# A change to a kernel

A Trainium2 kernel in raw Bass. Each change is traced through the code before it is run; then its result is given, and at the end why.

## The inputs

From the reference program:

~~~python
kernel_name = 'mk_prb_d2_jaxref_r8_e28b7a'
~~~

The reference program's inputs, by name, type and shape:

~~~text
L0_attn_tokens: float32 [4, 1024, 128]
L0_attn_wq: float32 [8, 128, 64]
L0_attn_wk: float32 [8, 128, 64]
L0_attn_wv: float32 [8, 128, 64]
L0_attn_wo: float32 [8, 64, 128]
L0_attn_w_lr: float32 [128, 2]
L0_attn_w_target: float32 [128, 128]
L0_attn_w_gates: float32 [128, 8]
L0_attn_rms_w: float32 [128]
L0_ffn_W_r: float32 [128, 128]
L0_ffn_W_k: float32 [128, 128]
L0_ffn_W_v: float32 [128, 128]
L0_ffn_mu_r: float32 [128]
L0_ffn_mu_k: float32 [128]
L1_attn_W_in: float32 [128, 384]
L1_attn_W_ctrl: float32 [128, 136]
L1_attn_b_ctrl: float32 [136]
L1_attn_w_q: float32 [128, 1, 4]
L1_attn_w_k: float32 [128, 1, 4]
L1_attn_w_v: float32 [128, 1, 4]
L1_attn_W_out: float32 [128, 128]
L1_attn_b_out: float32 [128]
L1_attn_ramp_logit: float32 [128]
L1_ffn_w1: float32 [512, 128]
L1_ffn_b1: float32 [512]
L1_ffn_w2: float32 [128, 512]
L1_ffn_b2: float32 [128]
~~~

## The kernel

This version passes the check below. Parts that the changes do not touch are left out, as marked.

~~~python
from contextlib import ExitStack
import concourse.bass as bass
from concourse import mybir
ALU = mybir.AluOpType
ACT = mybir.ActivationFunctionType
AX = mybir.AxisListType
F32 = mybir.dt.float32
BF16 = mybir.dt.bfloat16
ds = bass.ds
P = 128
EPS_LN = 1e-5
EPS_RMS = 1.1920928955078125e-07
MASKED = -1e30
Z_MIN = -44.0
def build(nc, A, out):
    B, N, D = A["L0_attn_tokens"].shape
    H, _, E = A["L0_attn_wq"].shape
    NT = N // P
    TILES = B * NT
    QUADS = TILES // 4
    PAIRS = H // 2
    STEPS = B * PAIRS
    UNITS = 2 * NT
# ... lines 24 to 30 left out
    FT = A["L1_ffn_w1"].shape[0] // P
    assert E1 == SUB == 32 and B == 4 and NB == 4
    x_dram = A["L0_attn_tokens"].rearrange("b (t p) d -> p (b t) d", p=P)
    out_dram = out.rearrange("b (t p) d -> p (b t) d", p=P)
    with ExitStack() as ctx:
        def sb(name, shape, dt=F32):
            return ctx.enter_context(nc.sbuf_tensor(name, shape, dt))
        sems = {}
        shared = {}
        for family, steps in {
            "conv": [f"conv{i}_{k}" for k in (2, 1, 0) for i in range(3)] + [f"conv{i}_done" for i in range(3)],
            "join": ["T2_raw", "T0_ready", "Z0_ready", "Tx0_ready"]
            + [f"{x}{k}_ready" for k in (1, 2, 3) for x in ("Z", "T", "Tx")] + ["Z4_ready", "Tx4_ready"],
            "state": ["St0_ready", "St1_ready", "St2_ready", "St3_ready"],
            "norm": ["sq_ready", "ss_raw", "ss_ready", "rn_a", "rn_b", "rn_ready"],
            "control": ["ctl_raw", "ctl_ready", "al_ready"],
            "read": ["rd_ready", "rsq_ready", "rss_raw", "rss_ready", "rrs_a", "rrs_b", "rrs_ready", "rdn_ready"],
            "qkv_done": [f"qkv{i}_done" for i in range(3)],
            "ffn_done": [f"ffn{t}_done" for t in range(FT)],
            "tok_turned": [f"tok{i}_turned" for i in range(3)],
            "join_products": [f"{x}{k}_done" for k in range(4) for x in ("Y", "ZY")],
            "AS_done": [f"AS{q}_done" for q in range(NB)],
            "qkv_ready": [f"qkv{i}_ready" for i in range(3)],
            "sigmoid": ["sg_e", "sg_l", "sg_ready"],
            "ce": [f"ce{i}_{x}" for x in ("e", "l", "s") for i in range(3)],
            "silu": [f"silu{i}_ready" for i in range(3)],
            "h_ready": [f"h{t}_ready" for t in range(FT)],
            "Bx_ready": [f"Bx{k}_ready" for k in range(4)],
# ... lines 59 to 64 stand in the diff
                shared[step] = (family, len(steps), i)
        def count(name, s):
            _, per, i = shared.get(name, (name, 1, 0))
            return s * per + (i + 1)
        def S(name):
            name = shared.get(name, (name,))[0]
            if name not in sems:
                sems[name] = ctx.enter_context(nc.semaphore(name))
            return sems[name]
        ps_all = ctx.enter_context(nc.psum_tensor("ps_all", [P, 8, 512], F32))
        def bank(i, n=1):
            return ps_all[:, i, :] if n == 1 else ps_all[:, i:i + n, :].rearrange("p b n -> p (b n)")
        X = sb("X", [P, TILES, D])
        stats = sb("stats", [P, TILES, 6])
        mean = sb("mean", [P, TILES])
        var = sb("var", [P, TILES])
        ve = sb("ve", [P, TILES])
        rstd = sb("rstd", [P, TILES])
        rms2 = sb("rms2", [P, TILES])
        rrms = sb("rrms", [P, TILES])
        ident = sb("ident", [P, P])
        identb = sb("identb", [P, P], BF16)
        causal = sb("causal", [P, P], BF16)
        w_in = sb("w_in", [P, 3 * D])
        w_ctrl = sb("w_ctrl", [P, CT])
        w_out = sb("w_out", [P, D])
        b_ctrl = sb("b_ctrl", [P, CT])
        b_out_sb = sb("b_out", [P, D])
# ... lines 93 to 95 left out
        conv_w = sb("conv_w", [P, 3, 4])
        w1T = sb("w1T", [P, FT * P])
        w2T = sb("w2T", [P, FT, D])
        masks = sb("masks", [P, 2 * P + NB + 8 * SUB])
        upto = masks[:, 0:P]
        beyond = masks[:, P:2 * P]
        in_block = masks[:, 2 * P:2 * P + NB]
        compact = masks[:, 2 * P + NB:].rearrange("p (k j) -> p k j", j=SUB)
        eye, below, upto_c = compact[:, 0, :], compact[:, 1, :], compact[:, 2, :]
        merge = compact[:, 3:8, :]
        persistent = sb
        l0 = ExitStack()
        def sb(name, shape, dt=F32):
            return l0.enter_context(nc.sbuf_tensor(name, shape, dt))
        wv_sb = sb("wv_sb", [P, H, E])
        wg_sb = sb("wg_sb", [P, H])
        rms_w = sb("rms_w", [P, 1])
        wqk = sb("wqk", [P, 2, 2 * E])
        wo_sb = sb("wo_sb", [P, PAIRS, D])
        w3 = sb("w3", [P, 3, D])
        w3T = sb("w3T", [P, 3, D])
        mu = sb("mu", [P, 4])
        TT = sb("TT", [P, B * N])
        V = sb("V", [P, TILES, H * E])
        G = sb("G", [P, TILES, H])
        Pbuf = sb("Pbuf", [P, 4, N])
        PT = sb("PT", [P, 2, N])
        Qp = sb("Qp", [P, 2, N])
# ... lines 124 to 129 stand in the diff
        rs = sb("rs", [P, UNITS])
        rinv = sb("rinv", [P, UNITS])
        gs = sb("gs", [P, 4, 2])
        xn = Pbuf[:, 0, 0:512].rearrange("p (t d) -> p t d", t=4)
        tn = Pbuf[:, 0, 512:1024].rearrange("p (t d) -> p t d", t=4)
        xT = sb("xT", [P, 2, 1 + 512])
        tS = sb("tS", [P, 2, 512])
        xr = Pbuf[:, 1, 512:1024]
        xk = Pbuf[:, 2, 0:512]
        tmr = Pbuf[:, 2, 512:1024]
        tmk = Pbuf[:, 3, 0:512]
        kr = Pbuf[:, 3, 512:1024]
        ka = PT[:, 0, 0:512]
        er = PT[:, 0, 512:1024]
        fo = PT[:, 1, 512:1024]
        eg = sb("eg", [P, 2, 32])
        w12 = sb("w12", [P, 2, 512])
        w12s = sb("w12s", [P, 2, 512])
        alpha = sb("alpha", [P, FT + 1])
        l0.close()
        sb = persistent
        xn1 = sb("xn1", [P, B, D])
        x1T = sb("x1T", [P, 512])
        qkv_in = sb("qkv_in", [P, 3, B, 3 + P])
        cy = sb("cy", [P, 3, B, P])
        ce = sb("ce", [P, 3, B, P])
        tok = sb("tok", [P, 3, B, D])
        sq = sb("sq", [P, 2, B, D])
# ... lines 158 to 211 left out
        def _(sp):
            for b in range(B):
                sp.dma_start(X[:, b * NT:(b + 1) * NT, :], x_dram[:, b * NT:(b + 1) * NT, :]).then_inc(S("x_loaded"), 16)
# ... lines 215 to 223 left out
                sp.dma_start(dst[:, :], A["L1_attn_" + name]).then_inc(S("l1_loaded"), 16)
            for name, dst in (("L1_attn_b_ctrl", b_ctrl), ("L1_attn_b_out", b_out_sb), ("L1_attn_ramp_logit", ramp),
                              ("L1_ffn_b2", b2row)):
                sp.dma_start(dst[:, :], A[name].partition_broadcast(P)).then_inc(S("l1_loaded"), 16)
            sp.dma_start(masks[:, :], A["masks"]).then_inc(S("l1_loaded"), 16)
            for t in range(FT):
                sp.dma_start(b1col[:, t:t + 1], A["L1_ffn_b1"][t * P:(t + 1) * P].rearrange("(p a) -> p a", a=1)).then_inc(S("l1_loaded"), 16)
            for i, name in enumerate(("w_q", "w_k", "w_v")):
                sp.dma_start(conv_w[:, i, :], A["L1_attn_" + name].rearrange("d a k -> d (a k)")).then_inc(S("l1_loaded"), 16)
            sp.dma_start(w12[:, 0, :].rearrange("p (t d) -> p t d", t=FT),
                         A["L1_ffn_w1"].rearrange("(t p) d -> p t d", p=P)).then_inc(S("w12_loaded"), 16)
            sp.dma_start(w12[:, 1, :], A["L1_ffn_w2"]).then_inc(S("w12_loaded"), 16)
            def load_qk(p):
                sp.dma_start(wqk[:, 0, :].rearrange("d (h e) -> d h e", h=2),
                             A["L0_attn_wq"][ds(p * 2, 2)].rearrange("h d e -> d h e")).then_inc(S("wqk_loaded"), 16)
                sp.dma_start(wqk[:, 1, :].rearrange("d (h e) -> d h e", h=2),
                             A["L0_attn_wk"][ds(p * 2, 2)].rearrange("h d e -> d h e")).then_inc(S("wqk_loaded"), 16)
            load_qk(0)
            with sp.Fori(0, STEPS) as n:
                nxt = sp.snap(((n + 1) % PAIRS))
                sp.wait_ge(S("proj_done"), n + 1)
                load_qk(nxt)
            sp.wait_ge(S("wqk_loaded"), 32 * (STEPS + 1))
            with sp.Fori(0, NT) as s:
                sp.wait_ge(S("res_ready"), s + 1)
                sp.dma_start(out_dram.rearrange("p (g t) d -> p g t d", g=B)[:, :, ds(s, 1), :].rearrange("p g a d -> p g (a d)"),
                             res[:, :, :]).then_inc(S("stored"), 16)
            sp.wait_ge(S("stored"), 16 * (NT + 1))
# ... lines 252 to 257 stand in the diff
            g.wait_ge(S("ident_zero"), 2)
            g.affine_select(out=ident[:, :], in_=ident[:, :], compare_op=ALU.not_equal, fill=1.0,
                            base=0, pattern=[[-1, P]], channel_multiplier=1).then_inc(S("ident_set"), 1)
            g.affine_select(out=causal[:, :], in_=causal[:, :], compare_op=ALU.is_ge, fill=MASKED,
                            base=0, pattern=[[-1, P]], channel_multiplier=1).then_inc(S("causal_set"), 1)
            g.wait_ge(S("ident_set"), 1)
            g.tensor_copy(identb[:, :], ident[:, :]).then_inc(S("causal_set"), 1)
            g.wait_ge(S("mu_loaded"), 32)
            for c in (0, 2):
                g.tensor_scalar(mu[:, c + 1:c + 2], mu[:, c:c + 1], -1.0, 1.0, ALU.mult, ALU.add).then_inc(S("mu_set"), 1)
            g.wait_ge(S("mu_set"), 2)
            def shift(i, qd):
                g.wait_ge(S("xT_ready"), i + 1)
                g.tensor_tensor(tmr, xT[:, qd, 0:512], mu[:, 1:2].to_broadcast([P, 512]), ALU.mult)
                g.tensor_tensor(tmk, xT[:, qd, 0:512], mu[:, 3:4].to_broadcast([P, 512]), ALU.mult).then_inc(S("shift_ready"), 1)
                g.wait_ge(S("tS_ready"), i + 1)
                g.tensor_copy(TT[:, ds(i * 512, 512)], tS[:, qd, :]).then_inc(S("TT_ready"), 1)
            def group(i, qd, ahead=True):
                g.wait_ge(S("kr_ready"), i + 1)
                g.tensor_tensor(ka, kr, kr, ALU.mult).then_inc(S("ka_ready"), 1)
                if ahead:
                    shift(i + 1, 1 - qd)
            shift(0, 0)
            with g.Fori(0, B - 1) as b:
                group(b * 2, 0)
                group(b * 2 + 1, 1)
            group(QUADS - 2, 0)
            group(QUADS - 1, 1, False)
            g.wait_ge(S("sign_ready"), 3)
            g.wait_ge(S("alpha_ready"), 2)
            for t in range(FT):
                g.tensor_tensor(w12s[:, 0, t * D:(t + 1) * D], w12s[:, 0, t * D:(t + 1) * D],
                                alpha[:, t:t + 1].to_broadcast([P, D]), ALU.mult)
            g.tensor_tensor(w12s[:, 1, :], w12s[:, 1, :], alpha[:, FT:FT + 1].to_broadcast([P, FT * P]),
                            ALU.mult).then_inc(S("bin_step"), 1)
            g.wait_ge(S("bin_step"), 1)
# ... lines 294 to 299 stand in the diff
            g.memset(ones[:, :], 1.0)
            g.memset(qkv_in[:, :, :, :], 0.0)
            g.memset(la_wide[:, :], 0.0).then_inc(S("l1_zero"), 1)
            g.memset(St[:, :, :, :], 0.0)
            g.memset(res[:, :, :], 0.0).then_inc(S("stored"), 16)
            g.memset(Bx[:, 0, :, :], 0.0)
            g.memset(Tx[:, :, :], 0.0)
            g.memset(Bx[:, 1, :, :], 0.0)
            g.memset(Px[:, :, :], 0.0)
            g.memset(Ax[:, :, :, :], 0.0)
            g.memset(gam_t[:, :, :], 0.0).then_inc(S("l1_zero"), 1)
            g.wait_ge(S("l1_zero"), 1)
            def tt(out, a, b, op, done=None):
                ins = g.tensor_tensor(out, a, b, op)
                if done:
                    ins.then_inc(S(done), 1)
            def over(ap, shape, at):
                return ap.unsqueeze(at).to_broadcast(shape)
            G3 = [P, GH, SUB]
            G4 = [P, B, H1, SUB]
            def front_gates(s, p):
                for i in range(3):
                    g.wait_ge(S(f"ce{i}_s"), count(f"ce{i}_s", s))
                    tt(cy[:, i, :, :], cy[:, i, :, :], ce[:, i, :, :], ALU.mult, f"silu{i}_ready")
                bt = sg[:, :, H1:2 * H1]
                tt(gam_b[:, :, :].rearrange("p (g h) j -> p g h j", g=B), over(bt, G4, 3),
                   below.unsqueeze(1).unsqueeze(1).to_broadcast(G4), ALU.mult, "bm_ready")
                tt(ogr[:, p, :, :], sg[:, :, 2 * H1:], over(ramp[:, :], [P, B, D], 1), ALU.mult, "ogr_ready")
                g.wait_ge(S("tok_ready"), count("tok_ready", s))
# ... lines 329 to 331 left out
                tt(laG[:, :, :], over(la.rearrange("p g h -> p (g h)"), G3, 2), over(below, G3, 1), ALU.mult, "laG_ready")
                tt(laX[:, :, :].rearrange("p g (h e) -> p g h e", h=H1), over(la, G4, 3),
                   ones[:, :].unsqueeze(1).unsqueeze(1).to_broadcast(G4), ALU.mult, "laX_ready")
            def front_decays(s, p):
                bt = sg[:, :, H1:2 * H1]
                g.wait_ge(S("gam_ready"), count("gam_ready", s))
                g.wait_ge(S("bm_ready"), count("bm_ready", s))
                tt(gam_m[:, :, :], gam[:, :, :], over(upto_c, G3, 1), ALU.mult, "gam_m_ready")
                tt(gam_b[:, :, :], gam_b[:, :, :], gam[:, :, :], ALU.mult, "gam_b_ready")
# ... lines 341 to 346 left out
                tt(Rv[:, p, :, SUB:], kn, over(bD[:, :], G3, 2), ALU.mult, "Rv_ready")
                tt(Qd[:, p, :, :], qn, over(dec[:, p, 0:16], G3, 2), ALU.mult, "Qd_ready")
# ... lines 349 to 358 left out
            with g.Fori(0, NT // 2 - 1) as i:
                front(i * 2 + 1, 1)
                front(i * 2 + 2, 0)
            front(NT - 1, 1)
        @block.scalar
        def _(act):
            act.wait_ge(S("w3_turned"), 1)
            act.activation(w3T[:, :, :], bank(0)[:, 0:384].rearrange("p (i d) -> p i d", i=3), ACT.Copy).then_inc(S("w3T_ready"), 1)
# ... lines 367 to 371 left out
            def first_root(y, x, t, nth):
                act.wait_ge(S("root_in"), nth)
                act.activation(t, x, ACT.Ln).then_inc(S("root_log"), 1)
                act.wait_ge(S("root_log"), nth)
# ... lines 376 to 379 left out
            def turned_x(i, qd):
                act.wait_ge(S("xn_turned"), i + 1)
                if qd == 1:
                    act.wait_ge(S("xT_ready"), i)
                    act.activation(xT[:, 1, 0:1], xT[:, 0, 512:513], ACT.Copy)
                act.activation(xT[:, qd, 1:513], bank(0), ACT.Copy).then_inc(S("xT_ready"), 1)
            def group(i, qd, ahead=True):
                def values(k):
                    act.wait_ge(S("v_done"), i * 4 + (k * 2 + 1))
                    act.activation(V[:, ds(i * 4 + k * 2, 1), :].rearrange("p a n -> p (a n)"),
                                   bank(6), ACT.Copy).then_inc(S("V_even"), 1)
                act.wait_ge(S("k_done"), i + 1)
                act.activation(kr, bank(2), ACT.Relu).then_inc(S("kr_ready"), 1)
                act.wait_ge(S("z_ready"), i * 2 + 1)
                act.activation(eg[:, qd, :], eg[:, qd, :], ACT.Exp, scale=-1.0).then_inc(S("z_exp"), 1)
                act.wait_ge(S("z_ready"), i * 2 + 2)
                act.activation(er, er, ACT.Exp, scale=-1.0).then_inc(S("z_exp"), 1)
                if ahead:
                    turned_x(i + 1, 1 - qd)
                values(0)
                act.wait_ge(S("z_exp"), i * 2 + 2)
                act.activation(eg[:, qd, :], eg[:, qd, :], ACT.Ln, bias=1.0).then_inc(S("z_log"), 1)
                act.activation(er, er, ACT.Ln, bias=1.0).then_inc(S("z_log"), 1)
                values(1)
                act.wait_ge(S("z_log"), i * 2 + 2)
                act.activation(er, er, ACT.Exp, scale=-1.0).then_inc(S("z_sigmoid"), 1)
                act.activation(eg[:, qd, :], eg[:, qd, :], ACT.Exp, scale=-1.0).then_inc(S("z_sigmoid"), 1)
            turned_x(0, 0)
            with act.Fori(0, B - 1) as b:
                group(b * 2, 0)
                group(b * 2 + 1, 1)
# ... lines 411 to 417 stand in the diff
            qk_evac(1)
            with act.Fori(0, STEPS) as n:
                for k in range(UNITS + 2):
                    if k < UNITS:
                        W = (k // 2 + 1) * P
                        if k >= 4:
                            act.wait_ge(S("PT_turned"), n * UNITS + (k - 3))
                        act.wait_ge(S("max_ready"), n * UNITS + (k + 1))
                        act.activation(Pbuf[:, k % 4, 0:W], bank(2 * (k % 2), 2)[:, 0:W], ACT.Exp,
                                       bias=nb[:, k:k + 1], accum_out=rs[:, k:k + 1]).then_inc(S("exp_done"), 1)
                    if k >= 2 and (k - 2) // 2 >= 4:
                        u = k - 2
                        W = (u // 2 + 1) * P
                        act.wait_ge(S("PT_turned"), n * UNITS + (u + 1))
                        act.wait_ge(S("pv_done"), n * UNITS + (u - 1))
                        act.activation(PT[:, u % 2, 512:W], bank(5)[:, 0:W - 512], ACT.Copy).then_inc(S("PT_hi"), 1)
                    if k in (10, UNITS + 1):
                        half = int(k != 10)
# ... lines 436 to 441 stand in the diff
            def cp(s, out, src, done, after=None, func=ACT.Copy, **kw):
                if after:
                    act.wait_ge(S(after), count(after, s))
                ins = act.activation(out, src, func, **kw)
                if done:
                    ins.then_inc(S(done), 1)
            def spread(s, dst, src, done, after):
                act.wait_ge(S(after), count(after, s))
                for q in range(NB):
                    r = slice(q * SUB, (q + 1) * SUB)
                    ins = act.activation(dst[r, :, q * SUB:(q + 1) * SUB], src[r, :, :], ACT.Copy)
                ins.then_inc(S(done), 1)
            def f_x1T(s):
                cp(s, x1T[:, :], bank(0), "x1T_ready", "xn1_turned")
                act.activation(qkv_in[:, :, :, 0:3].rearrange("p i g k -> p (i g) k"),
                               qkv_in[:, :, :, P:P + 3].rearrange("p i g k -> p (i g) k"), ACT.Copy).then_inc(S("halo_ready"), 1)
            def f_qkv(s):
                act.wait_ge(S("halo_ready"), count("halo_ready", s))
                for i in range(3):
                    act.wait_ge(S(f"qkv{i}_done"), count(f"qkv{i}_done", s))
                    act.activation(cy[:, i, :, :], bank(1 + i).rearrange("p (g t) -> p g t", g=B), ACT.Copy,
                                   scale=conv_w[:, i, 3:4])
                    act.activation(qkv_in[:, i, :, 3:], bank(1 + i).rearrange("p (g t) -> p g t", g=B),
                                   ACT.Copy).then_inc(S(f"qkv{i}_ready"), 1)
            def f_sigmoid_e(s):
                cp(s, sg[:, :, :], ctl[:, :, :], "sg_e", "ctl_ready", ACT.Exp, scale=-1.0)
                for i in range(3):
                    cp(s, ce[:, i, :, :], ce[:, i, :, :], f"ce{i}_e", f"conv{i}_done", ACT.Exp, scale=-1.0)
# ... lines 470 to 500 left out
            def b_maps(s):
                act.wait_ge(S("Ac_ready"), count("Ac_ready", s))
                for h in range(H1):
                    r = slice(h * E1, (h + 1) * E1)
                    ins = act.activation(Ax[r, :, :, h * E1:(h + 1) * E1].rearrange("p q g e -> p (q g) e"),
                                         Ac[r, :, :, :].rearrange("p q g e -> p (q g) e"), ACT.Copy)
# ... lines 507 to 551 left out
            with act.Fori(0, NT // 2 - 1) as i:
                round_of(i * 2, 0, True)
                round_of(i * 2 + 1, 1, True)
            round_of(NT - 2, 0, True)
            round_of(NT - 1, 1, False)
        @block.tensor
        def _(pe):
# ... lines 559 to 596 left out
                    if t >= 2:
                        pe.wait_ge(S("V_odd" if t % 2 else "V_even"), i * 2 + 1)
                    pe.matmul(bank(6 + t % 2), tS[:, qd, t * P:(t + 1) * P],
                              wv_sb[:, :, :].rearrange("p h e -> p (h e)"), start=True, stop=True).then_inc(S("v_done"), 1)
                pe.wait_ge(S("ka_ready"), i + 1)
                for t in range(4):
                    ins = pe.matmul(bank(4)[:, t * P:(t + 1) * P], ka[:, t * P:(t + 1) * P], w3T[:, 2, :],
                                    start=True, stop=True)
                ins.then_inc(S("v2_done"), 1)
                if ahead:
                    gates(i + 1, 1 - qd)
            turn(0)
            gates(0, 0)
            with pe.Fori(0, B - 1) as b:
                group(b * 2, 0)
                group(b * 2 + 1, 1)
            group(QUADS - 2, 0)
            group(QUADS - 1, 1, False)
            def project(i, c_first):
                b_next = i // PAIRS
                for c in range(2):
                    ins = pe.matmul(bank(2 * c_first + c), wqk[:, c_first, :],
                                    TT[:, ds(b_next * N + c * 512, 512)], start=True, stop=True)
                return ins
            pe.wait_ge(S("V_even"), TILES // 2)
            pe.wait_ge(S("V_odd"), TILES // 2)
            pe.wait_ge(S("TT_ready"), QUADS)
            pe.wait_ge(S("x_ffn"), QUADS)
# ... lines 625 to 634 stand in the diff
                for k in range(UNITS + 3):
                    if k < UNITS:
                        ib, hh = divmod(k, 2)
                        if k == 0:
                            pe.wait_ge(S("qk_act"), n + 1)
                            pe.wait_ge(S("qk_dve"), n + 1)
                        if k >= 2:
                            pe.wait_ge(S("exp_done"), n * UNITS + (k - 1))
                        for c in range(ib // 4 + 1):
                            w = min(512, (ib + 1) * P - c * 512)
                            last = c == ib // 4
                            ins = pe.matmul(bank(2 * (k % 2) + c)[:, 0:w], Qp[:, hh, ib * P:(ib + 1) * P],
                                            K[:, c * 512:c * 512 + w], start=True, stop=not last)
                        d0 = (ib % 4) * P
# ... lines 649 to 663 stand in the diff
                        pe.wait_ge(S("exp_done"), n * UNITS + (u + 1))
                        for j in range(u // 2 + 1):
# ... lines 666 to 671 stand in the diff
                        half = int(k != 10)
                        pe.wait_ge(S("Sx_ready"), n * 2 + (half + 1))
                        if half:
                            pe.wait_ge(S("OT_ready"), n * 2 + 1)
                        for t in range(4):
                            ins = pe.transpose(bank(7 - half)[:, t * P:(t + 1) * P],
                                               Sx[:, t, :, :].rearrange("p h e -> p (h e)"), ident[:, :])
                        ins.then_inc(S("R_turned"), 1)
                    if 3 <= k:
                        u = k - 3
                        ib, hh = divmod(u, 2)
# ... lines 683 to 688 stand in the diff
                        if u >= 8:
                            pe.wait_ge(S("PT_hi"), n * 8 + (u - 7))
                        for j in range(ib + 1):
                            ins = pe.matmul(bank(6 + ib // 4)[64 * hh:64 * hh + 64, (ib % 4) * P:(ib % 4 + 1) * P],
# ... lines 693 to 702 stand in the diff
            pe.wait_ge(S("bin_ready"), 1)
            pe.wait_ge(S("qk_act"), STEPS + 1)
            pe.wait_ge(S("qk_dve"), STEPS + 1)
            for i in range(2):
                for t in range(FT):
                    ins = pe.transpose(bank(i)[:, t * P:(t + 1) * P], w12[:, i, t * P:(t + 1) * P], ident[:, :])
            ins.then_inc(S("bin_done"), 1)
            pe.wait_ge(S("l1_loaded"), 16 * 15)
            pe.wait_ge(S("bin_turned"), 2)
            pe.wait_ge(S("l1_zero"), 1)
            def wait(s, *names):
                for name in names:
                    pe.wait_ge(S(name), count(name, s))
            def wait_small(s, *names):
                pe.wait_ge(S("l1_zero"), 1)
                wait(s, *names)
            def f_xn(s):
                wait(s, "xn1_ready")
                for g in range(B):
                    ins = pe.transpose(bank(0)[:, g * P:(g + 1) * P], xn1[:, g, :], ident[:, :])
                ins.then_inc(S("xn1_turned"), 1)
            def f_qkv(s):
                wait(s, "x1T_ready")
                for i in range(3):
                    pe.matmul(bank(1 + i), w_in[:, i * D:(i + 1) * D], x1T[:, :], start=True, stop=True).then_inc(S(f"qkv{i}_done"), 1)
            def f_control(s):
                wait(s, "qkv0_ready")
                for g in range(B):
# ... lines 731 to 738 left out
            def f_decay(s):
                wait(s, "laG_ready", "tok_ready")
# ... lines 741 to 743 left out
                wait(s, "laX_ready")
# ... lines 745 to 797 left out
            def b_w(s, p):
                wait(s, "Tx4_ready", "Rv_ready")
# ... lines 800 to 897 left out
            with pe.Fori(0, NT // 2 - 1) as i:
                round_of(i * 2, 0, True)
                round_of(i * 2 + 1, 1, True)
            round_of(NT - 2, 0, True)
            round_of(NT - 1, 1, False)
        @block.vector
        def _(v):
            def row_moments(name, raw="stats_raw"):
                even, odd = stats[:, :, 1], stats[:, :, 4]
                v.wait_ge(S(raw), B)
                v.tensor_tensor(mean[:, :], even, odd, ALU.add).then_inc(S(name), 1)
                v.tensor_tensor(ve[:, :], even, odd, ALU.subtract).then_inc(S(name), 1)
                v.tensor_tensor(rms2[:, :], stats[:, :, 2], stats[:, :, 5], ALU.add).then_inc(S(name), 1)
# ... lines 911 to 914 left out
                v.scalar_tensor_tensor(var[:, :], rms2[:, :], 1.0 / D, ve[:, :], ALU.mult, ALU.add).then_inc(S("stats_done"), 1)
            def tile_stats(q, name):
                for t in range(NT):
                    ins = v.bn_stats(stats[:, ds(q * NT + t, 1), :].rearrange("p a s -> p (a s)"),
                                     X[:, ds(q * NT + t, 1), :].rearrange("p a d -> p (a d)"))
                ins.then_inc(S(name), 1)
            def refine_root(y, x, t, nth):
                v.wait_ge(S("root_exp"), nth)
                v.tensor_tensor(t, y, y, ALU.mult).then_inc(S("root_step"), 1)
                v.wait_ge(S("root_step"), nth * 3 - 2)
                v.scalar_tensor_tensor(t, t, -0.5, x, ALU.mult, ALU.mult).then_inc(S("root_step"), 1)
                v.wait_ge(S("root_step"), nth * 3 - 1)
                v.scalar_tensor_tensor(y, t, 1.5, y, ALU.add, ALU.mult).then_inc(S("root_step"), 1)
                v.wait_ge(S("root_step"), nth * 3)
            v.wait_ge(S("x_loaded"), 16 * B)
            with v.Fori(0, B) as q:
# ... lines 931 to 933 left out
            v.tensor_scalar(ve[:, :], var[:, :], EPS_LN, None, ALU.add).then_inc(S("root_in"), 1)
# ... lines 935 to 939 left out
            v.tensor_scalar(ve[:, :], ve[:, :], EPS_RMS, None, ALU.add).then_inc(S("root_in"), 1)
# ... lines 941 to 943 left out
            def normalise(i):
                for t in range(4):
                    ins = v.tensor_scalar(xn[:, t, :], X[:, ds(i * 4 + t, 1), :].rearrange("p a d -> p (a d)"),
                                          mean[:, ds(i * 4 + t, 1)], rstd[:, ds(i * 4 + t, 1)],
# ... lines 948 to 950 left out
                for t in range(4):
                    ins = v.tensor_scalar(tn[:, t, :], xn[:, t, :], rrms[:, ds(i * 4 + t, 1)], None, ALU.mult)
# ... lines 953 to 956 left out
            def values(i, k):
                v.wait_ge(S("v_done"), i * 4 + (k * 2 + 2))
                v.tensor_copy(V[:, ds(i * 4 + (k * 2 + 1), 1), :].rearrange("p a n -> p (a n)"),
                              bank(7)).then_inc(S("V_odd"), 1)
            def mixed(i, qd):
                v.wait_ge(S("shift_ready"), i + 1)
                v.scalar_tensor_tensor(xr, xT[:, qd, 1:513], mu[:, 0:1], tmr, ALU.mult, ALU.add)
                v.scalar_tensor_tensor(xk, xT[:, qd, 1:513], mu[:, 2:3], tmk, ALU.mult, ALU.add).then_inc(S("xrk_ready"), 1)
            def group(i, qd, ahead=True):
# ... lines 966 to 981 left out
                v.tensor_tensor(X[:, ds(i * 4, 4), :], X[:, ds(i * 4, 4), :], fo.rearrange("p (t d) -> p t d", t=4),
                                ALU.add).then_inc(S("x_ffn"), 1)
                v.wait_ge(S("z_sigmoid"), i * 2 + 2)
                v.tensor_scalar(G[:, ds(i * 4, 4), :], eg[:, qd, :].rearrange("p (t h) -> p t h", t=4), 1.0, None,
# ... lines 986 to 989 left out
            with v.Fori(0, B - 1) as b:
                group(b * 2, 0)
                group(b * 2 + 1, 1)
            group(QUADS - 2, 0)
            group(QUADS - 1, 1, False)
            v.wait_ge(S("w12_loaded"), 32)
            v.tensor_reduce(alpha[:, 0:FT], w12[:, 0, :].rearrange("p (t d) -> p t d", t=FT), AX.X, ALU.add,
                            apply_absolute_value=True)
            v.tensor_reduce(alpha[:, FT:FT + 1], w12[:, 1, :], AX.X, ALU.add, apply_absolute_value=True).then_inc(S("alpha_sum"), 1)
# ... lines 999 to 1002 left out
            v.tensor_scalar(ramp[:, :], ramp[:, :], 1.0, None, ALU.add).then_inc(S("ramp_step"), 1)
            v.wait_ge(S("ramp_step"), 1)
            v.reciprocal(ramp[:, :], ramp[:, :]).then_inc(S("ramp_ready"), 1)
            def copy_v(i, pr):
                v.tensor_scalar(Vp[:, :, :], V[:, ds((i // PAIRS) * NT, NT), ds(pr * 2 * E, 2 * E)], 1.0, None,
# ... lines 1008 to 1010 left out
            v.tensor_scalar(Vp[:, :, :], V[:, 0:NT, 0:2 * E], 1.0, None, ALU.mult).then_inc(S("Vp_ready"), 1)
            v.wait_ge(S("proj_done"), 1)
            v.tensor_copy(K[:, :], bank(2, 2)).then_inc(S("qk_dve"), 1)
            v.wait_ge(S("x_ffn"), QUADS)
            v.memset(gs[:, 0, 0:1], 0.0).then_inc(S("x1_done"), 1)
            with v.Fori(0, B) as batch:
                tile0 = v.snap(batch * NT)
                with v.Fori(0, PAIRS) as pr:
                    n = v.snap(batch * PAIRS + pr)
                    nxt = v.snap((n + 1) % STEPS)
                    nxt_pair = v.snap((n + 1) % PAIRS)
                    for k in range(UNITS + 2):
                        if k < UNITS:
                            W = (k // 2 + 1) * P
                            v.wait_ge(S("scores_done"), n * UNITS + (k + 1))
                            v.tensor_reduce(nb[:, k:k + 1], bank(2 * (k % 2), 2)[:, 0:W], AX.X, ALU.max,
                                            negate=True).then_inc(S("max_ready"), 1)
                        if k >= 2:
                            u = k - 2
                            W = min(512, (u // 2 + 1) * P)
                            if u >= 2:
                                v.wait_ge(S("pv_done"), n * UNITS + (u - 1))
                            v.wait_ge(S("PT_turned"), n * UNITS + (u + 1))
                            v.tensor_copy(PT[:, u % 2, 0:W], bank(4)[:, 0:W]).then_inc(S("PT_lo"), 1)
                        if k in (9, UNITS + 1):
                            half = int(k != 9)
                            v.wait_ge(S("exp_done"), n * UNITS + (8 * half + 8))
                            v.reciprocal(rinv[:, 8 * half:8 * half + 8], rs[:, 8 * half:8 * half + 8]).then_inc(S("gs_step"), 1)
                            v.wait_ge(S("gs_step"), n * 4 + (2 * half + 1))
                            v.tensor_tensor(gs[:, :, :], rinv[:, 8 * half:8 * half + 8].rearrange("p (t h) -> p t h", h=2),
                                            G[:, ds(tile0 + 4 * half, 4), ds(pr * 2, 2)], ALU.mult).then_inc(S("gs_step"), 1)
                            v.wait_ge(S("gs_step"), n * 4 + (2 * half + 2))
                            v.tensor_copy(Sx[:, :, :, :], gs[:, :, :].unsqueeze(3).to_broadcast([P, 4, 2, E])).then_inc(S("Sx_ready"), 1)
                        if k == 12:
                            v.wait_ge(S("pv_done"), n * UNITS + 8)
                            v.wait_ge(S("R_ready"), n * 2 + 1)
                            v.tensor_tensor(OT[:, 0:512], bank(6), R[:, 0, :], ALU.mult).then_inc(S("OT_ready"), 1)
                    v.wait_ge(S("proj_done"), n + 2)
                    v.tensor_copy(K[:, :], bank(2, 2)).then_inc(S("qk_dve"), 1)
                    v.wait_ge(S("pv_done"), n * UNITS + UNITS)
# ... lines 1051 to 1059 stand in the diff
            row_moments("row_step2", "stats_raw2")
            v.wait_ge(S("stats_done"), 2)
            v.tensor_scalar(ve[:, :], var[:, :], EPS_LN, None, ALU.add).then_inc(S("root_in"), 1)
            refine_root(rstd[:, :], ve[:, :], rms2[:, :], 3)
            v.wait_ge(S("bin_done"), 1)
            v.tensor_copy(w1T[:, :], bank(0)).then_inc(S("bin_turned"), 1)
            v.tensor_copy(w2T[:, :, :].rearrange("p t d -> p (t d)"), bank(1)).then_inc(S("bin_turned"), 1)
            v.wait_ge(S("l1_zero"), 1)
            XS = X[:, :, :].rearrange("p (g t) d -> p g t d", g=B)
            MS = mean[:, :].rearrange("p (g t) -> p g t", g=B)
            RS = rstd[:, :].rearrange("p (g t) -> p g t", g=B)
            def wait(s, *names):
                for name in names:
                    v.wait_ge(S(name), count(name, s))
            def over(ap, shape, at):
                return ap.unsqueeze(at).to_broadcast(shape)
            def flat(t):
                return t.rearrange("p g j -> p (g j)")
            def by_head(t, h):
                return t.rearrange("p (g h) j -> p g h j", g=B)[:, :, h, :]
            G3 = [P, GH, SUB]
            def f_xn(s):
                for g in range(B):
                    ins = v.tensor_scalar(xn1[:, g, :], XS[:, g, ds(s, 1), :].rearrange("p a d -> p (a d)"),
                                          MS[:, g, ds(s, 1)], RS[:, g, ds(s, 1)], ALU.subtract, ALU.mult)
                ins.then_inc(S("xn1_ready"), 1)
            def f_control(s):
                wait(s, "ctrl_done")
                for i in range(2):
                    ins = v.tensor_tensor(ctl[:, 2 * i:2 * i + 2, :], bank(i)[:, 0:2 * CT].rearrange("p (g c) -> p g c", g=2),
                                          over(b_ctrl[:, :], [P, 2, CT], 1), ALU.add)
# ... lines 1091 to 1093 left out
            def f_alpha(s):
                wait(s, "sg_ready")
                v.tensor_scalar(al[:, :, :], sg[:, :, 0:H1], 0.98, 0.01, ALU.mult, ALU.add).then_inc(S("al_ready"), 1)
            def f_conv(s, k):
                for i in range(3):
                    wait(s, f"qkv{i}_ready" if k == 2 else f"conv{i}_{k + 1}")
                    v.scalar_tensor_tensor(cy[:, i, :, :], qkv_in[:, i, :, k:k + P], conv_w[:, i, k:k + 1],
                                           cy[:, i, :, :], ALU.mult, ALU.add).then_inc(S(f"conv{i}_{k}"), 1)
# ... lines 1102 to 1110 left out
            def f_residual(s, p):
                wait(s, "ffn_out")
                v.tensor_tensor(acc[:, p, :, :].unsqueeze(2), XS[:, :, ds(s, 1), :], bank(2).rearrange("p (g a d) -> p g a d", g=B, a=1),
                                ALU.add).then_inc(S("acc_ready"), 1)
                wait(s, "acc_ready")
                v.tensor_tensor(acc[:, p, :, :], acc[:, p, :, :], over(b2row[:, :], [P, B, D], 1), ALU.add).then_inc(S("acc2_ready"), 1)
            def refine(y, x, t, names, s, last):
# ... lines 1118 to 1122 left out
                v.scalar_tensor_tensor(y, t, 1.5, y, ALU.add, ALU.mult).then_inc(S(last), 1)
            def f_sums(s):
# ... lines 1125 to 1129 left out
                v.tensor_reduce(ss[:, :, :], sq[:, :, :, :].rearrange("p i g (h e) -> p i (g h) e", e=E1), AX.X, ALU.add).then_inc(S("ss_raw"), 1)
# ... lines 1131 to 1139 left out
            def f_gam_t(s):
                wait(s, "gam_m_ready")
                v.transpose(flat(gam_t[:, :, :]), flat(gam_m[:, :, :])).then_inc(S("gam_t_ready"), 1)
            def f_kk(s, p):
                wait(s, "kk_done", "gam_b_ready")
# ... lines 1145 to 1175 left out
            def b_pw(s, p):
                wait(s, "PW_done", "Qd_ready")
# ... lines 1178 to 1194 left out
            def b_state(s):
                wait(s, "St0_ready", "Bc_ready")
                for q in range(NB):
                    wait(s, f"AS{q}_done")
                    v.tensor_tensor(St[:, q + 1, :, :], bank(4)[:, 0:P].rearrange("p (g j) -> p g j", g=B),
                                    Bc[:, q, :, :], ALU.add).then_inc(S(f"St{q + 1}_ready"), 1)
            def b_read(s):
                wait(s, "MS_done", "Ov_ready")
                for h in range(H1):
                    ins = v.tensor_tensor(by_head(rd[:, :, :], h), bank(4 + h)[:, 0:P].rearrange("p (g j) -> p g j", g=B), by_head(Ov[:, :, :], h), ALU.add)
                ins.then_inc(S("rd_ready"), 1)
            def b_read_sums(s):
# ... lines 1207 to 1209 left out
                v.tensor_reduce(rss[:, :], rsq, AX.X, ALU.add).then_inc(S("rss_raw"), 1)
                wait(s, "rss_raw")
                v.tensor_scalar(rss[:, :], rss[:, :], 1.0 / E1, 1e-6, ALU.mult, ALU.add).then_inc(S("rss_ready"), 1)
# ... lines 1213 to 1217 left out
            def b_out(s, p):
                wait(s, "out_done")
                v.tensor_tensor(ao[:, :, :], bank(7).rearrange("p (g d) -> p g d", g=B), over(b_out_row, [P, B, D], 1),
                                ALU.add).then_inc(S("ao1"), 1)
                wait(s, "ao1", "ogr_ready")
# ... lines 1223 to 1225 left out
                v.tensor_tensor(res[:, :, :], acc[:, p, :, :], ao[:, :, :], ALU.add).then_inc(S("res_ready"), 1)
# ... lines 1227 to 1280 left out
            with v.Fori(0, NT // 2 - 1) as i:
                round_of(i * 2, 0, True)
                round_of(i * 2 + 1, 1, True)
            round_of(NT - 2, 0, True, False)
            round_of(NT - 1, 1, False, False)
# ... lines 1286 to 1321 left out
~~~

## The check

Each version is built for the chip and then run in the instruction-level simulator with its race detector on. The run must end, and the outputs must be finite and agree with the reference within bounds. A version can fail by a data race, a semaphore race, a deadlock, NaN or inf, wrong values, a read of memory that it has not written, or a refusal by the build. The simulator fills memory that was never written with NaN and refuses most reads of bytes that still belong to an earlier tile.

## Change 1, to the kernel above

~~~diff
--- before.py
+++ after.py
@@ -59,6 +59,10 @@
             "Y_ready": [f"Y{k}_ready" for k in range(4)],
             "Bm_ready": [f"Bm{k}_ready" for k in range(4)],
             "roots": ["rn_l", "rn_e"],
+            "log_decays_ready": ["laG_ready", "laX_ready"],
+            "gam_masked": ["gam_m_ready", "gam_b_ready"],
+            "decayed": ["Rv_ready", "Qd_ready"],
+            "betas_ready": ["bm_ready", "ogr_ready"],
             "read_roots": ["rrs_l", "rrs_e"],
         }.items():
             for i, step in enumerate(steps):
@@ -124,6 +128,7 @@
         K = sb("K", [P, N])
         Vp = sb("Vp", [P, NT, 2 * E])
         OT = sb("OT", [P, N])
+        share = sb("share", [P, N])
         R = sb("R", [P, 2, 512])
         Sx = sb("Sx", [P, 4, 2, E])
         nb = sb("nb", [P, UNITS])
@@ -252,6 +257,7 @@
         @block.gpsimd
         def _(g):
             g.memset(ident[:, :], 0.0).then_inc(S("ident_zero"), 1)
+            g.memset(share[:, :], 0.0).then_inc(S("share_ready"), 1)
             g.memset(causal[:, :], 0.0).then_inc(S("ident_zero"), 1)
             g.memset(Qp[:, :, :], 0.0).then_inc(S("q_zero"), 1)
             g.memset(xT[:, 0, 0:1], 0.0).then_inc(S("halo_zero"), 1)
@@ -294,6 +300,13 @@
             g.tensor_tensor(w12s[:, :, :], w12s[:, :, :], w12[:, :, :], ALU.subtract).then_inc(S("bin_step"), 1)
             g.wait_ge(S("bin_step"), 2)
             g.tensor_tensor(w12[:, :, :], w12[:, :, :], w12s[:, :, :], ALU.add).then_inc(S("bin_ready"), 1)
+            g.wait_ge(S("x_ffn"), QUADS)
+            with g.Fori(0, B) as batch:
+                with g.Fori(0, PAIRS) as pr:
+                    g.wait_ge(S("share_ready"), batch * PAIRS + (pr + 2))
+                    rows = X[:, ds(batch * NT, NT), :]
+                    g.tensor_tensor(rows, rows, share[:, :].rearrange("p (t d) -> p t d", t=NT),
+                                    ALU.add).then_inc(S("x1_done"), 1)
             g.wait_ge(S("x1_done"), 1 + STEPS)
             g.wait_ge(S("bin_turned"), 2)
             g.wait_ge(S("ramp_ready"), 1)
@@ -411,7 +424,7 @@
             group(QUADS - 2, 0)
             group(QUADS - 1, 1, False)
             def qk_evac(nth):
-                act.wait_ge(S("proj_done"), nth)
+                act.wait_ge(S("q_proj_done"), nth)
                 act.activation(Qp[0:64, 0, :], bank(0, 2)[0:64, :], ACT.Copy, scale=SCALE)
                 act.activation(Qp[64:128, 1, :], bank(0, 2)[64:128, :], ACT.Copy, scale=SCALE).then_inc(S("qk_act"), 1)
             act.wait_ge(S("q_zero"), 1)
@@ -436,6 +449,9 @@
                         act.wait_ge(S("R_turned"), n * 2 + (half + 1))
                         act.activation(R[:, half, :], bank(7 - half), ACT.Copy).then_inc(S("R_ready"), 1)
                 qk_evac(n + 2)
+                act.wait_ge(S("x1_done"), n + 1)
+                act.wait_ge(S("wo_done"), n + 1)
+                act.activation(share[:, :], bank(6, 2), ACT.Copy).then_inc(S("share_ready"), 1)
             first_root(rstd[:, :], ve[:, :], rms2[:, :], 3)
             act.wait_ge(S("x1_done"), 1 + STEPS)
             act.wait_ge(S("l1_zero"), 1)
@@ -625,10 +641,10 @@
             pe.wait_ge(S("causal_set"), 2)
             pe.wait_ge(S("wo_loaded"), 16)
             pe.wait_ge(S("wqk_loaded"), 32)
-            for c in (0, 1):
+            for c, done in ((0, "q_proj_done"), (1, "proj_done")):
                 for j in range(2):
                     ins = pe.matmul(bank(2 * c + j), wqk[:, c, :], TT[:, j * 512:(j + 1) * 512], start=True, stop=True)
-            ins.then_inc(S("proj_done"), 1)
+                ins.then_inc(S(done), 1)
             with pe.Fori(0, STEPS) as n:
                 nxt = pe.snap((n + 1) % STEPS)
                 pr = pe.snap(n % PAIRS)
@@ -649,15 +665,9 @@
                         ins = pe.matmul(bank(2 * (k % 2) + ib // 4)[:, d0:d0 + P], identb[:, :], causal[:, :],
                                         start=False, stop=True)
                         ins.then_inc(S("scores_done"), 1)
-                    if k == UNITS:
-                        pe.wait_ge(S("wqk_loaded"), n * 32 + 64)
-                        pe.wait_ge(S("exp_done"), n * UNITS + (UNITS - 1))
-                        project(nxt, 0)
                     if 2 <= k < UNITS + 2:
                         u = k - 2
-                        if u == 0:
-                            pe.wait_ge(S("x1_done"), n + 1)
-                        else:
+                        if u > 0:
                             pe.wait_ge(S("PT_lo"), n * UNITS + u)
                             if u - 1 >= 8:
                                 pe.wait_ge(S("PT_hi"), n * 8 + (u - 8))
@@ -666,6 +676,10 @@
                             ins = pe.transpose(bank(4 + j // 4)[:, (j % 4) * P:(j % 4 + 1) * P],
                                                Pbuf[:, u % 4, j * P:(j + 1) * P], ident[:, :])
                         ins.then_inc(S("PT_turned"), 1)
+                    if k == UNITS:
+                        pe.wait_ge(S("wqk_loaded"), n * 32 + 64)
+                        pe.wait_ge(S("exp_done"), n * UNITS + (UNITS - 1))
+                        project(nxt, 0).then_inc(S("q_proj_done"), 1)
                     if k == UNITS + 1:
                         project(nxt, 1).then_inc(S("proj_done"), 1)
                     if k in (10, UNITS + 1):
@@ -683,6 +697,7 @@
                         pe.wait_ge(S("causal_set"), 2)
                         if u == 0:
                             pe.wait_ge(S("Vp_ready"), n + 1)
+                            pe.wait_ge(S("share_ready"), n + 1)
                         if u == 8:
                             pe.wait_ge(S("R_ready"), n * 2 + 1)
                         pe.wait_ge(S("PT_lo"), n * UNITS + (u + 1))
@@ -693,10 +708,11 @@
                                             Vp[:, j, 64 * hh:64 * hh + 64], PT[:, u % 2, j * P:(j + 1) * P],
                                             start=(j == 0), stop=(j == ib))
                         ins.then_inc(S("pv_done"), 1)
+                pe.wait_ge(S("R_ready"), n * 2 + 2)
                 for ib in range(NT):
                     if ib % 4 == 0:
                         pe.wait_ge(S("OT_ready"), n * 2 + (ib // 4 + 1))
-                    ins = pe.matmul(bank(4 + ib // 4)[:, (ib % 4) * P:(ib % 4 + 1) * P], OT[:, ib * P:(ib + 1) * P],
+                    ins = pe.matmul(bank(6 + ib // 4)[:, (ib % 4) * P:(ib % 4 + 1) * P], OT[:, ib * P:(ib + 1) * P],
                                     wo_sb[:, ds(pr, 1), :].rearrange("p a d -> p (a d)"), start=True, stop=True)
                 ins.then_inc(S("wo_done"), 1)
             pe.wait_ge(S("x1_done"), 1 + STEPS)
@@ -1051,9 +1067,6 @@
                     v.wait_ge(S("R_ready"), n * 2 + 2)
                     v.tensor_tensor(OT[:, 512:1024], bank(7), R[:, 1, :], ALU.mult).then_inc(S("OT_ready"), 1)
                     copy_v(nxt, nxt_pair)
-                    v.wait_ge(S("wo_done"), n + 1)
-                    v.tensor_tensor(X[:, ds(tile0, NT), :], X[:, ds(tile0, NT), :],
-                                    bank(4, 2).rearrange("p (t d) -> p t d", t=NT), ALU.add).then_inc(S("x1_done"), 1)
                 v.wait_ge(S("x1_done"), batch * PAIRS + (PAIRS + 1))
                 tile_stats(batch, "stats_raw2")
             v.wait_ge(S("x1_done"), 1 + STEPS)
~~~

### Trace

1. Hunks in order.
- Semaphore table: eight existing names are folded into four families (laG/laX, gam_m/gam_b, Rv/Qd, bm/ogr).
- New SBUF tensor `share` [P, N], fp32, in the `l0` region.
- gpsimd: early memset of `share`, inc `share_ready`.
- gpsimd: new nested loop adding `share` into `X`, inc `x1_done`.
- scalar: `qk_evac` waits `q_proj_done` instead of `proj_done`.
- scalar: end of step copies banks 6 and 7 to `share`.
- tensor: the first projection signals q and k separately.
- tensor: Q projection (banks 0, 1) moves behind the transposes of k == UNITS; the `x1_done` wait at u == 0 goes.
- tensor: first PV waits `share_ready`; the wo products move from banks 4, 5 to 6, 7 behind `R_ready`.
- vector: the `wo_done` wait and the add into `X` go.

2. Sizes. `OT[:, 512:1024]` fills the rest of N, so N = 1024, NT = 8, UNITS = 16. `bank(6)` holds H*E = 512 values and a pair fills 128 partitions, so E = 64, H = 8, PAIRS = 4, STEPS = 16. `share` costs 4096 bytes per partition. The printed `l0` tensors come to about 163,400 bytes with it (V 65,536; TT and Pbuf 16,384 each). The printed tensors made before them add about 28,000. That is near 187 KiB, against the roughly 208 KiB usable that the Trainium skill's SBUF page gives. A few persistent tensors are left out, but the margin is about 20 KiB.

3. Families. Could laX's increment meet laG's wait? `count` gives laG 2s+1 and laX 2s+2. The printed lines issue laG then laX, bm then ogr, gam_m then gam_b, Rv then Qd, all from gpsimd. The Trainium skill's PSUM page calls the GpSimdE queue strict FIFO, but its GPSIMD page warns that cores may start the next instruction early. Completion is a join of all eight cores, and each core runs its shares in order, so instruction N's join cannot come after N+1's. The counts mean the intended step.

4. `x1_done` and `share_ready` by hand. The memset of `share` gives `share_ready` = 1; vector's `v.memset(gs[:, 0, 0:1], 0.0)` gives `x1_done` = 1.
- n = 0: PE at u == 0 needs `share_ready` 1; scalar needs `x1_done` 1 and `wo_done` 1, copies, `share_ready` = 2; gpsimd waits 0*4+0+2 = 2, adds, `x1_done` = 2.
- n = 6 (batch 1, pr 2): scalar needs `x1_done` 7, meaning adds 0 to 5 are done; it raises `share_ready` to 8; gpsimd waits 4+2+2 = 8.
- n = 15: gpsimd waits 12+3+2 = 17; `x1_done` ends at 17 = 1+STEPS.
Two engines raise each semaphore. Vector's increment precedes gpsimd's through scalar's `x1_done` wait. Gpsimd's memset precedes scalar's first copy through PE's `share_ready` wait, then `wo_done`. That also orders the two writes of `share`.

5. `share` and `X`. Scalar overwrites `share` in step n only after add n-1 (`x1_done`, n + 1). The next add into the same rows follows a `share_ready` that scalar raised after that wait, so consecutive Pool adds are ordered by semaphores too. The first add follows `g.wait_ge(S("x_ffn"), QUADS)`, hence vector's FFN writes. `tile_stats(batch)` waits `batch * PAIRS + (PAIRS + 1)`: for batch 0 this is 5, which is four adds. Later adds touch other rows. All gpsimd operands are fp32 SBUF with shape [P, 8, 128]; no PSUM is touched by it.

6. Banks 6 and 7. Does wo overwrite something still being read? Bank 6 last held the half-1 R transposes (`bank(7 - half)`), which scalar reads into `R`; `pe.wait_ge(S("R_ready"), n * 2 + 2)` covers that. Vector's read of bank 6 is covered by `OT_ready` n*2+1. For ib = 4, `OT_ready` n*2+2 covers vector's read of bank 7. In the other direction, step n+1's first write there is PV u = 0 at k = 3, behind `share_ready` n+2, raised by scalar's copy of step n. The R transposes into bank 7 come at k = 10, later on PE. Each wo product is a single start and stop, so clearing bits across the bank harms no open group.

7. Banks 4 and 5 after the removed wait. For u = 0 in step n+1, the last readers are the PT copies of u = 15. PE already waited for `PT_lo` n*16+16 and `PT_hi` n*8+8 before PV of u = 15 at k = 18. At n = 0 the earlier user of bank 4 is the FFN; vector raises `x_ffn` after `fo`, and PE waits `x_ffn`, QUADS before the loop. The lines that form `fo` are left out, but that wait is PE's own.

8. Q projection at k = 16. Banks 0 and 1 held scores k = 14; `exp_done` n*16+15 covers scalar's read, and vector's max came before that exp. Scalar now evacuates after `q_proj_done` while PE may write banks 2 and 3: different banks. Does scalar's write of `Qp` meet a score still reading it? All 16 score groups precede the projection on PE, and the Trainium skill's TensorE page says matmuls start and end in program order. K's projection at k = 17 follows the u = 15 transposes, which wait `exp_done` n*16+16. SP reloads `wqk` on `proj_done`, still after both projections.

9. What else did vector's removed wait hold? `OT` is rewritten at k = 12 of step n+1 behind `pv_done` of that step, after wo n on PE. `copy_v` rewrites `Vp` after `pv_done` n*16+16. Both stay ordered. At the end, vector's last `copy_v` is no longer behind the final `x1_done`, yet gpsimd will memset L1 tensors over the `l0` bytes. Gpsimd also waits `bin_turned` 2, which vector raises after `copy_v`. Scalar, PE and vector wait `l1_zero` before using those tensors. This suspicion closes.

10. A cycle? At a batch end vector waits for gpsimd, gpsimd for scalar, scalar for `wo_done`, PE for `OT_ready` and `R_ready`, all raised earlier. Scalar's R half 1 precedes `qk_evac(n + 2)`, whose projection PE issues at k = 16 without needing it. Gpsimd reaches its loop after `sign_ready` and `alpha_ready`, whose increments are left out; no printed attention-loop line raises them, so nothing shown makes a cycle. PE's `bin_ready` wait is after the loop and gpsimd raises it before its own.

11. Values. Column ib*128+d of banks 6 and 7 is token tile ib, feature d, so `"p (t d) -> p t d"` matches X's rows. The sum is the former one through an fp32 copy.

12. No fault stands. The riskiest new access is wo into bank 6 where the R transposes sat, closed by `pe.wait_ge(S("R_ready"), n * 2 + 2)`; next is reuse of banks 6 and 7, closed by `pe.wait_ge(S("share_ready"), n + 1)`. The forecast is a pass.

Verdict before the run: it passes the check (chance of passing: 90 in 100).

### Result

The version passed the check.

## Why change 1 passed

A near version failed with a data race:

~~~text
PsumBankConflict: PSUM bank conflict (core 0): PE WRITE(ps_all) and the earlier Activation READ(ps_all) both use PSUM bank 6, partitions 0-31, and nothing orders them: the earlier instruction is Activation instruction #120 and engine PE is only synchronized with Activation instructions through #119.
Prior Instruction I-689 : ACT Activation wait:S[R_turned]>=R[Activation_tmp_686] out=[dt.float32@R_set+512:[[1024, 128], [1, 512]]] in=[dt.float32@ps_all_set+3072:[[4096, 128], [1, 512]], 0, 1, 0] func=ActivationFunctionType.Copy  update:S[R_ready]++1
[cut]
~~~

From that version to this one:

~~~diff
--- before.py
+++ after.py
@@ -709,4 +709,5 @@
                                             start=(j == 0), stop=(j == ib))
                         ins.then_inc(S("pv_done"), 1)
+                pe.wait_ge(S("R_ready"), n * 2 + 2)
                 for ib in range(NT):
                     if ib % 4 == 0:
~~~

The easiest place to break was the move of the wo products from banks 4, 5 to banks 6, 7. At k = 17 PE puts the half-1 R transposes in bank 6 (`bank(7 - half)`), and scalar then reads them by `act.activation(R[:, half, :], bank(7 - half), ACT.Copy)`.

The first wo product writes bank 6 at ib = 0. Before that write the loop waits only for `OT_ready` n*2+1, which vector raises from the first half. `OT_ready` n*2+2, which vector raises after waiting for `R_ready` n*2+2, is asked for only at ib = 4, once bank 6 is written.

`pe.wait_ge(S("R_ready"), n * 2 + 2)` before the loop closes this. The near version lacks only that line. Its message names a PE WRITE and an Activation READ on bank 6, I-689, with output offset 512 in `R` and input offset 3072 = 6 × 512 in `ps_all`: the half-1 copy. PE was synchronized only through Activation #119, not #120.

The rule, in the message and on the Trainium skill's PSUM page, is that different engines' accesses to one bank and quadrant must be ordered. For the next step, `pe.wait_ge(S("share_ready"), n + 1)` keeps PV off banks 6 and 7 until scalar has copied them.

The trace in hindsight. The forecast was right. Step 6 decided it: it asked whether wo overwrites bank 6 while scalar reads the R transposes, and closed it with the very wait that the near version lacks. Step 12 ranked that access first.

Recounted: 17 for the last `x1_done`, 5 for batch 0's statistics, and about 163,400 bytes of printed `l0` tensors agree.

Step 7 rested in part on the left-out lines that form `fo`, step 10 on the unseen increments of `sign_ready` and `alpha_ready`, and step 2 on unseen persistent tensors. The pass settles these for the build and the simulator. Step 3's order of Pool completions is settled there too; a chip run was not run.

To carry over. When a matmul output moves to other PSUM banks, list the last reader of each new bank on every engine, and check that a wait covering it stands before the first write to that bank, not only before a later write in the same loop.
